# Reworked computation of the per-edge B-norm term and the pipeline schedule of the edge-variance block

A Trainium2 kernel in raw Bass, reviewed for correctness before it was run.

## The reference

~~~python
import numpy as np
import jax
import jax.numpy as jnp
def _softmax(x, axis=-1):
    return jax.nn.softmax(x, axis=axis)
def _gelu(x):
    return jax.nn.gelu(x, approximate=True)
def _silu(x):
    return jax.nn.silu(x)
def _sigmoid(x):
    return jax.nn.sigmoid(x)
def _layernorm(x, axis=-1, eps=1e-05):
    m = jnp.mean(x, axis=axis, keepdims=True)
    v = jnp.var(x, axis=axis, keepdims=True)
    return (x - m) / jnp.sqrt(v + eps)
def _scatter_add(tgt, idx, src, axis=0):
    return tgt.at[idx].add(src)
def _segment_sum(src, seg, n):
    return jax.ops.segment_sum(src, seg, n)
kernel_name = 'mk_adj_seq_d2_adj_r2_e6bbbb'
def setup_inputs(seed: int=0):
    np.random.seed(seed)
    _w = jnp.asarray
    def _rec_inputs():
        import jax
        import jax.numpy as jnp
        _gk = jax.random.key(seed)
        x = -0.0005207 + 1.001 * jax.random.normal(jax.random.fold_in(_gk, 1), (128, 64, 128), jnp.float32)
        _a = jax.random.bernoulli(jax.random.fold_in(_gk, 2), 0.0625, (128, 64, 64))
        _a = jnp.logical_or(_a, jnp.swapaxes(_a, -1, -2))
        _a = jnp.logical_or(_a, jnp.eye(64, dtype=bool))
        _af = _a.astype(jnp.float32)
        _af = _af * jax.random.uniform(jax.random.fold_in(_gk, 3), (128, 64, 64), jnp.float32, 0.05, 0.000488281)
        adj = _af
        return (x, adj)
    x, adj = _rec_inputs()
    def _L0_gnn_setup():
        import jax, jax.numpy as jnp
        import numpy as np
        EPS = 0.001
        key = jax.random.key(seed)
        k1, k2, k3, k4 = jax.random.split(key, 4)
        B, N, F = (8, 1024, 128)
        x = jax.random.normal(k1, (B, N, F), dtype=jnp.float32)
        a = jax.random.uniform(k2, (B, N, N), dtype=jnp.float32) / N
        W = jax.random.normal(k3, (F, F), dtype=jnp.float32) * (1.0 / np.sqrt(F))
        b = jnp.zeros((F,), dtype=jnp.float32)
        gamma = jnp.ones((F,), dtype=jnp.float32)
        beta = jnp.zeros((F,), dtype=jnp.float32)
        return {'x': x, 'a': a, 'W': W, 'b': b, 'gamma': gamma, 'beta': beta}
    _L0_gnn_all = _L0_gnn_setup()
    _L0_gnn_in = {k: v for k, v in _L0_gnn_all.items() if k in ('W', 'b', 'gamma', 'beta')}
    del _L0_gnn_all
    def _L1_gnn_setup():
        import jax, jax.numpy as jnp
        import numpy as np
        B, N, D, H = (32, 64, 128, 128)
        LN_EPS = 1e-05
        def _mlp(x, W1, b1, g, beta, W2, b2):
            h = x @ W1 + b1
            mu = jnp.mean(h, axis=-1, keepdims=True)
            var = jnp.var(h, axis=-1, keepdims=True)
            h = (h - mu) * jax.lax.rsqrt(var + LN_EPS) * g + beta
            h = jax.nn.gelu(h, approximate=False)
            return h @ W2 + b2
        key = jax.random.key(seed)
        ks = jax.random.split(key, 10)
        s = lambda fan_in: 1.0 / np.sqrt(fan_in)
        return {'slots': jax.random.normal(ks[0], (B, N, D), dtype=jnp.float32), 'adjacency': jax.random.uniform(ks[1], (B, N, N), dtype=jnp.float32), 'We1': jax.random.uniform(ks[2], (2 * D, H), minval=-s(2 * D), maxval=s(2 * D), dtype=jnp.float32), 'be1': jnp.zeros((H,), jnp.float32), 'ge': jnp.ones((H,), jnp.float32), 'bge': jnp.zeros((H,), jnp.float32), 'We2': jax.random.uniform(ks[3], (H, D), minval=-s(H), maxval=s(H), dtype=jnp.float32), 'be2': jnp.zeros((D,), jnp.float32), 'Wn1': jax.random.uniform(ks[4], (2 * D, H), minval=-s(2 * D), maxval=s(2 * D), dtype=jnp.float32), 'bn1': jnp.zeros((H,), jnp.float32), 'gn': jnp.ones((H,), jnp.float32), 'bgn': jnp.zeros((H,), jnp.float32), 'Wn2': jax.random.uniform(ks[5], (H, D), minval=-s(H), maxval=s(H), dtype=jnp.float32), 'bn2': jnp.zeros((D,), jnp.float32)}
    _L1_gnn_all = _L1_gnn_setup()
    _L1_gnn_in = {k: v for k, v in _L1_gnn_all.items() if k in ('We1', 'be1', 'ge', 'bge', 'We2', 'be2', 'Wn1', 'bn1', 'gn', 'bgn', 'Wn2', 'bn2')}
    del _L1_gnn_all
    return {'x': x, 'adj': adj, 'L0_gnn_W': _L0_gnn_in['W'], 'L0_gnn_b': _L0_gnn_in['b'], 'L0_gnn_gamma': _L0_gnn_in['gamma'], 'L0_gnn_beta': _L0_gnn_in['beta'], 'L1_gnn_We1': _L1_gnn_in['We1'], 'L1_gnn_be1': _L1_gnn_in['be1'], 'L1_gnn_ge': _L1_gnn_in['ge'], 'L1_gnn_bge': _L1_gnn_in['bge'], 'L1_gnn_We2': _L1_gnn_in['We2'], 'L1_gnn_be2': _L1_gnn_in['be2'], 'L1_gnn_Wn1': _L1_gnn_in['Wn1'], 'L1_gnn_bn1': _L1_gnn_in['bn1'], 'L1_gnn_gn': _L1_gnn_in['gn'], 'L1_gnn_bgn': _L1_gnn_in['bgn'], 'L1_gnn_Wn2': _L1_gnn_in['Wn2'], 'L1_gnn_bn2': _L1_gnn_in['bn2']}
def reference(x, adj, L0_gnn_W, L0_gnn_b, L0_gnn_gamma, L0_gnn_beta, L1_gnn_We1, L1_gnn_be1, L1_gnn_ge, L1_gnn_bge, L1_gnn_We2, L1_gnn_be2, L1_gnn_Wn1, L1_gnn_bn1, L1_gnn_gn, L1_gnn_bgn, L1_gnn_Wn2, L1_gnn_bn2):
    import jax
    import jax.numpy as jnp
    def _L0_gnn_ref(x, a, W, b, gamma, beta):
        import jax, jax.numpy as jnp
        import numpy as np
        EPS = 0.001
        h = jnp.einsum('bnm,bmf->bnf', a, x @ W) + b
        mu = jnp.mean(h, axis=1, keepdims=True)
        var = jnp.var(h, axis=1, keepdims=True)
        hn = (h - mu) * jax.lax.rsqrt(var + EPS) * gamma + beta
        s = hn * jax.nn.sigmoid(hn)
        return s + x
    def _L1_gnn_ref(slots, adjacency, We1, be1, ge, bge, We2, be2, Wn1, bn1, gn, bgn, Wn2, bn2):
        import jax, jax.numpy as jnp
        import numpy as np
        B, N, D, H = (32, 64, 128, 128)
        LN_EPS = 1e-05
        def _mlp(x, W1, b1, g, beta, W2, b2):
            h = x @ W1 + b1
            mu = jnp.mean(h, axis=-1, keepdims=True)
            var = jnp.var(h, axis=-1, keepdims=True)
            h = (h - mu) * jax.lax.rsqrt(var + LN_EPS) * g + beta
            h = jax.nn.gelu(h, approximate=False)
            return h @ W2 + b2
        b, n, d = slots.shape
        ei = jnp.broadcast_to(slots[:, :, None, :], (b, n, n, d))
        ej = jnp.broadcast_to(slots[:, None, :, :], (b, n, n, d))
        edge_feat = jnp.concatenate([ei, ej], axis=-1)
        edge_out = _mlp(edge_feat, We1, be1, ge, bge, We2, be2)
        mask = 1.0 - jnp.eye(n, dtype=slots.dtype)
        w = adjacency * mask
        messages = jnp.einsum('bij,bijd->bid', w, edge_out)
        node_input = jnp.concatenate([slots, messages], axis=-1)
        delta = _mlp(node_input, Wn1, bn1, gn, bgn, Wn2, bn2)
        return slots + delta
    x = _L0_gnn_ref(x, adj, L0_gnn_W, L0_gnn_b, L0_gnn_gamma, L0_gnn_beta)
    x = _L1_gnn_ref(x, adj, L1_gnn_We1, L1_gnn_be1, L1_gnn_ge, L1_gnn_bge, L1_gnn_We2, L1_gnn_be2, L1_gnn_Wn1, L1_gnn_bn1, L1_gnn_gn, L1_gnn_bgn, L1_gnn_Wn2, L1_gnn_bn2)
    return x
_drawn_inputs = setup_inputs
def setup_inputs(seed=0):
    import zlib
    import numpy as np
    out = dict(_drawn_inputs(seed))
    spreads = {'L0_gnn_b': (0.0, 0.8),
     'L0_gnn_gamma': (1.0, 0.2),
     'L0_gnn_beta': (0.0, 0.1),
     'L1_gnn_be1': (0.0, 0.8),
     'L1_gnn_ge': (1.0, 0.6),
     'L1_gnn_bge': (0.0, 0.8),
     'L1_gnn_be2': (0.0, 0.713),
     'L1_gnn_bn1': (0.0, 0.1),
     'L1_gnn_gn': (1.0, 0.2),
     'L1_gnn_bgn': (0.0, 0.27),
     'L1_gnn_bn2': (0.0, 0.1)}
    factors = {}
    for name, (base, spread) in spreads.items():
        noise = np.random.default_rng([zlib.crc32(name.encode()), seed]).standard_normal(out[name].shape)
        drawn = base * np.exp(spread * noise) if base else spread * noise
        out[name] = jnp.asarray(drawn.astype(out[name].dtype))
    for name, factor in factors.items():
        out[name] = (out[name] * factor).astype(out[name].dtype)
    return out
~~~

## The kernel before

This version passed the check below.

Parts that the change does not touch are left out, as marked.

~~~python
from contextlib import ExitStack
import numpy as np
import concourse.bass as bass
from concourse import mybir
F32 = mybir.dt.float32
F32R = mybir.dt.float32r
ACT = mybir.ActivationFunctionType
ALU = mybir.AluOpType
AX = mybir.AxisListType
P = 128
NB = 128
N = 64
D = 128
GB = 4
NG = NB // GB
JH = 2
JW = N // JH
Q = P // JW
T = N // Q
GE = JH * GB * T
CH = 512
NC = NB * N // CH
PAIRS = CH // P
EPS0, EPS1 = 1e-3, 1e-5
C_ID, C_OFF, C_OFFE, C_CEN, C_NB, C_BM, C_ROW, C_SEL = 0, 128, 256, 384, 512, 1024, 1032, 1034
C_ALL = C_SEL + T * P
TB = 4
AW = N // TB
R_B, R_A, R_S, R_C = 0, 2 * JW, 2 * JW + 2 * AW, 2 * JW + 2 * AW + 4 * GB
R_END = R_C + 2
CT = 2
CW = CT * GB * D
CK = JH * T // CT
LAG = 4
RING = 8
OPERAND = {c: (c,) for c in range(GB)}
TURN = 7
def constants():
    c = np.zeros((P, C_ALL), np.float32)
    eye = np.eye(P, dtype=np.float32)
    c[:, C_ID:C_ID + P] = eye
    c[:, C_OFF:C_OFF + P] = 1 - eye
    c[:, C_CEN:C_CEN + P] = eye - 1.0 / D
    e = np.arange(P)
    q, jj = e // JW, e % JW
    for jh in range(JH):
        for g in range(GB):
            for t in range(T):
                c[:, C_OFFE + (jh * GB + g) * T + t] = Q * t + q != JW * jh + jj
    for b in range(2):
        for jh in range(JH):
            c[N * b + JW * jh + jj, C_NB + (b * JH + jh) * P + e] = 1
    for part in range(4):
        for g in range(GB):
            c[R_S + GB * part + g, C_BM + 4 * (part % 2) + g] = 1
    for part in range(2):
        c[R_C + part, C_BM + 4 * part:C_BM + 4 * part + GB] = 1
    c[:R_C, C_ROW], c[R_C:, C_ROW + 1] = 1, 1
    sel = c[:, C_SEL:].reshape(P, T, P)
    sel[R_C:R_END] = 1
    for t in range(T):
        for lo in (0, 1):
            sel[R_B + 2 * jj + lo, t, e] = 1
            sel[R_A + 2 * (Q * (t % (T // TB)) + q) + lo, t, e] = 1
    return c
def steps(eng, n, body, head, tail):
    assert head % 2 == 0 and (n - head - tail) % 2 == 0
    for k in range(head):
        body(k, k % 2, k // 2)
    with eng.Fori(0, (n - head - tail) // 2) as i:
        body(i * 2 + head, 0, i + head // 2)
        body(i * 2 + head + 1, 1, i + head // 2)
    for k in range(n - tail, n):
        body(k, k % 2, k // 2)
def build(nc, x, adj, consts, w, out):
    with ExitStack() as ctx:
        def sb(name, shape, dt=F32):
            return ctx.enter_context(nc.sbuf_tensor(name, shape, dt))
        def sem(name):
            return ctx.enter_context(nc.semaphore(name))
        psum = ctx.enter_context(nc.psum_tensor("psum", [P, 8 * 512], F32))
        bank = [psum[:, 512 * i:512 * i + 512] for i in range(8)]
        x1T = sb("x1T", [P, NB * N])
        hT = sb("hT", [P, NB * N])
        wE = sb("wE", [P, NG * GE])
# ... lines 86 to 106 left out
        adM_d = nc.dram_tensor("adM_d", [NC, P, CH], F32, kind="Internal").ap()
        s_d = nc.dram_tensor("s_d", [NG, JH, 2, GB * T, P], F32, kind="Internal").ap()
        x_d = nc.dram_tensor("x_d", [NG, 2 * P, GB * D], F32, kind="Internal").ap()
# ... lines 110 to 113 left out
        with nc.Block() as block:
# ... lines 115 to 129 left out
            def _(pool):
                for name, c in col_of.items():
                    pool.dma_start(cols[:, c:c + 1], w[name].unsqueeze(1)).then_inc(c_in, 16)
            @block.tensor
            def _(pe):
                pe.wait_ge(w_in, 192)
                pe.wait_ge(c_in, 128)
                pe.matmul(bank[0][:, 0:2], cst[:, C_CEN:C_CEN + P], cols[:, BE1:BE1 + 2], start=True, stop=True).then_inc(w_psum, 1)
                pe.wait_ge(w_cols, 1)
                pe.matmul(bank[1][:, 0:D], cols[:, BE1C:BE1C + 1].broadcast_to([P, P]), ident, start=True, stop=True).then_inc(w_psum, 1)
                pe.matmul(bank[4][:, 0:D], cols[:, BN1C:BN1C + 1].broadcast_to([P, P]), ident, start=True, stop=True)
                pe.transpose(bank[2][:, 0:D], wt["We2"][:], ident)
# ... lines 142 to 144 left out
                pe.matmul(bank[3][:, D:2 * D], turned[:, D:2 * D], wt["Wnb"][:], start=False, stop=True,
                          skip_group_check=True).then_inc(w_psum, 1)
            @block.scalar
            def _(act):
                act.wait_ge(w_in, 192)
                for jh in range(JH):
                    act.copy(pick[jh][0:R_END, :], big[0:R_END, 0:T * P]).then_inc(w_done, 1)
                act.wait_ge(w_row, 6 + 2 * GB)
                act.copy(nodes[1][R_S:R_END, :].rearrange("p (b n) -> p b n", b=TB),
                         big[R_S:R_END, 5400:5400 + GB * D].unsqueeze(1).broadcast_to([R_END - R_S, TB, GB * D]))
            @block.vector
            def _(v):
                v.memset(ones[:], 1.0)
                v.memset(wblk[:], 0.0)
                v.memset(cols[:, EPSC:EPSC + 1], EPS0)
                v.memset(cols[:, EPSC + 1:EPSC + 2], EPS1).then_inc(w_ready, 1)
                v.wait_ge(w_in, 192)
                r = 1
                for i, name in enumerate(("Wa", "Wb", "Wna", "Wnb")):
                    m = cols[:, MEAN4 + i:MEAN4 + i + 1]
                    v.tensor_reduce(m, wt[name][:], AX.X, ALU.add).then_inc(w_ready, 1)
                    v.wait_ge(w_ready, r + 1)
                    v.tensor_scalar(m, m, 1.0 / D, None, ALU.mult).then_inc(w_ready, 1)
                    v.wait_ge(w_ready, r + 2)
                    v.tensor_scalar(wt[name][:], wt[name][:], m, None, ALU.subtract).then_inc(w_ready, 1)
                    r += 3
                v.wait_ge(w_ready, r)
                v.tensor_tensor(wt["Wag"][:], wt["Wa"][:], ge_b[:], ALU.mult)
                v.tensor_tensor(wt["Wbg"][:], wt["Wb"][:], ge_b[:], ALU.mult)
                v.wait_ge(w_psum, 1)
                v.tensor_copy(cols[:, BE1C:BE1C + 2], bank[0][:, 0:2]).then_inc(w_cols, 1)
                v.wait_ge(w_psum, 2)
                v.wait_ge(w_psum, 3)
                v.tensor_copy(turned, bank[2][:, 0:2 * D]).then_inc(w_cols, 1)
                rows = slice(R_S, R_END)
                be1_g, row_b = big[rows, 4800:4800 + D], big[rows, 4600:4600 + D]
                v.tensor_tensor(be1_g, bank[1][rows, 0:D], ge_b[rows, :], ALU.mult).then_inc(w_row, 1)
                v.wait_ge(w_psum, 4)
                v.tensor_copy(bn1_b[:], bank[4][:, 0:D])
                v.tensor_copy(wt["We2"][:], bank[3][:, 0:D])
                v.tensor_copy(be2_b[:], bank[3][:, D:2 * D])
                v.wait_ge(w_row, 1)
                v.tensor_scalar(be1_g, be1_g, cst[rows, C_ROW + 1:C_ROW + 2], None, ALU.mult).then_inc(w_row, 1)
                v.wait_ge(w_row, 2)
                v.scalar_tensor_tensor(out=row_b, in0=bge_b[rows, :], scalar=cst[rows, C_ROW:C_ROW + 1], in1=be1_g,
                                       op0=ALU.mult, op1=ALU.add).then_inc(w_row, 1)
                v.wait_ge(w_row, 3)
                hi, lo, hi_g = big[rows, 5000:5000 + D], big[rows, 5200:5200 + D], big[rows, 5400:5400 + GB * D]
# ... lines 193 to 195 left out
                v.wait_ge(w_row, 5)
                v.tensor_tensor(lo, row_b, hi, ALU.subtract).then_inc(w_row, 1)
                for g in range(GB):
                    v.tensor_scalar(hi_g[:, D * g:D * g + D], hi, cst[rows, C_BM + g:C_BM + g + 1], None, ALU.mult).then_inc(w_row, 1)
                v.wait_ge(w_row, 6 + GB)
                for g in range(GB):
                    v.scalar_tensor_tensor(out=hi_g[:, D * g:D * g + D], in0=lo, scalar=cst[rows, C_BM + 4 + g:C_BM + 5 + g],
                                           in1=hi_g[:, D * g:D * g + D], op0=ALU.mult, op1=ALU.add).then_inc(w_row, 1)
                v.wait_ge(w_row, 6 + 2 * GB)
                v.tensor_copy(nodes[0][rows, :].rearrange("p (b n) -> p b n", b=TB),
# ... lines 206 to 220 left out
        with nc.Block() as block:
            @block.sync
            def _(sp):
                sp.wait_ge(z0, 1)
                for k2 in range(NC // 2):
# ... lines 226 to 228 left out
                    sp.dma_start(hT[:, 2 * CH * k2:2 * CH * k2 + 2 * CH].rearrange("p (c d) -> p c d", d=D),
                                 x_rows[2 * CH * k2:2 * CH * k2 + 2 * CH, :].rearrange("(c p) d -> p c d", p=P)).then_inc(in0[p], 16)
                    for b2 in range(2):
                        sp.dma_start(big[N * b2:N * b2 + N, 2 * CH * p:2 * CH * p + 2 * CH]
                                     .rearrange("p (c b j) -> p c b j", b=2, j=N)[:, :, b2, :],
                                     adj[16 * k2:16 * k2 + 16].rearrange("(c b) i j -> b i c j", b=2)[b2]).then_inc(in0[p], 16)
                    for k in (2 * k2, 2 * k2 + 1):
                        for jh in range(JH):
# ... lines 237 to 239 left out
            def _(pe):
                def turn(k):
                    p = k % 4
                    x_bank, ad_bank, lin_bank = t_banks[k % 2]
# ... lines 244 to 250 left out
                    for jh in range(JH):
                        last = pe.transpose(lin_bank[:, P * jh:P * jh + P], lin[k][:, P * jh:P * jh + P], ident)
                    last.then_inc(t_done, 1)
                def neighbours(k):
                    p = k % 2
# ... lines 256 to 258 left out
                    for c in range(4):
                        last = pe.matmul(bank[3][:, 128 * c:128 * c + 128], xin[k][:, 128 * c:128 * c + 128],
                                         adT[p][:, 128 * c:128 * c + 128], start=True, stop=True)
                    last.then_inc(y_done, 1)
                def product(k):
                    pe.wait_ge(yT_done, k + 1)
                    if k >= 1:
                        pe.wait_ge(hT_done, k)
                    pe.matmul(bank[4][:], wt["W"][:], yT[k % 2], start=True, stop=True).then_inc(h_done, 1)
                for k in range(NC + 2):
                    if k < NC:
# ... lines 270 to 275 left out
            def _(act):
                for k in range(NC + 2):
                    if k < NC:
                        act.wait_ge(t_done, k + 1)
                        act.copy(x1T[:, CH * k:CH * k + CH], t_banks[k % 2][0][:]).then_inc(xT_done, 1)
                    if 1 <= k <= NC:
                        act.wait_ge(adT_done, k)
                        act.dma_start(adM_d[k - 1], adM[(k - 1) % 2]).then_inc(adM_out[(k - 1) % 2], 16)
                        act.wait_ge(y_done, k)
                        if k >= 3:
                            act.wait_ge(h_done, k - 2)
                        act.copy(yT[(k - 1) % 2], bank[3][:]).then_inc(yT_done, 1)
                    if k >= 2:
                        act.wait_ge(h_done, k - 1)
                        act.activation(hT[:, CH * (k - 2):CH * (k - 1)], bank[4][:], ACT.Identity,
                                       bias=cols[:, B0:B0 + 1]).then_inc(hT_done, 1)
                for p in range(2):
                    act.wait_ge(adM_out[p], 16 * (NC // 2))
            @block.vector
            def _(v):
                for k in range(NC + 2):
                    p = k % 2
                    if k < NC:
# ... lines 299 to 306 left out
                        v.tensor_tensor(wE[:, 256 * k:256 * k + 256].rearrange("p (c h r) -> p c h r", c=2, h=JH),
                                        lin_bank[:, 0:256].rearrange("p (h c r) -> p c h r", c=2, h=JH),
                                        cst[:, C_OFFE:C_OFFE + P].rearrange("p (h r) -> p h r", h=JH)
                                        .unsqueeze(1).broadcast_to([P, 2, JH, GB * T]), ALU.mult).then_inc(adT_done, 1)
                    if k >= 2:
                        v.wait_ge(hT_done, k - 1)
                        for b in range(8 * (k - 2), 8 * (k - 1)):
                            last = v.bn_stats(bn[:, 6 * b:6 * b + 6], hT[:, N * b:N * b + N])
                        last.then_inc(bn_done, 1)
            @block.gpsimd
            def _(pool):
                pool.memset(big[:, 0:4 * CH], 0.0).then_inc(z0, 1)
        a_dve, a_var, a_sd = map(sem, ("a_dve", "a_var", "a_sd"))
        with nc.Block() as block:
            @block.vector
            def _(v):
                n = 0
                def then(ins):
                    nonlocal n
                    n += 1
                    ins.then_inc(a_dve, 1)
                    v.wait_ge(a_dve, n)
                st = bn.rearrange("p (b s) -> p b s", s=6)
                me, ve, mo, vo = (st[:, :, i] for i in (1, 2, 4, 5))
                mean, var, tmp = big[:, 0:128], big[:, 128:256], big[:, 256:384]
                scale, shift = sc[:, 0:128], sc[:, 128:256]
                then(v.tensor_tensor(mean, me, mo, ALU.add))
                then(v.tensor_tensor(tmp, me, mo, ALU.subtract))
                then(v.tensor_tensor(tmp, tmp, tmp, ALU.mult))
                then(v.tensor_tensor(var, ve, vo, ALU.add))
                then(v.tensor_scalar(var, var, 1.0 / N, None, ALU.mult))
                then(v.tensor_scalar(mean, mean, 0.5, None, ALU.mult))
                v.scalar_tensor_tensor(out=var, in0=tmp, scalar=0.25, in1=var, op0=ALU.mult, op1=ALU.add).then_inc(a_var, 1)
                v.wait_ge(a_sd, 1)
                then(v.reciprocal(scale, tmp))
                then(v.tensor_scalar(scale, scale, cols[:, GAM:GAM + 1], None, ALU.mult))
                then(v.tensor_tensor(tmp, mean, scale, ALU.mult))
                v.tensor_scalar(shift, tmp, -1.0, cols[:, BET:BET + 1], ALU.mult, ALU.add)
            @block.scalar
            def _(act):
                act.wait_ge(a_var, 1)
                act.activation(big[:, 256:384], big[:, 128:256], ACT.Sqrt, bias=cols[:, EPSC:EPSC + 1]).then_inc(a_sd, 1)
        AT = [big[:, 0 + 512 * i:512 + 512 * i] for i in range(2)]
        BT = [big[:, 1024 + 512 * i:1536 + 512 * i] for i in range(2)]
        A2 = [big[:, 2048 + 512 * i:2560 + 512 * i] for i in range(2)]
        B2 = [big[:, 3072 + 512 * i:3584 + 512 * i] for i in range(2)]
        nbs = [big[:, 4096 + 4 * i:4100 + 4 * i] for i in range(2)]
        b2s = [big[:, 4112 + 16 * i:4128 + 16 * i] for i in range(2)]
        sE = hT[:, 0:NG * GE]
        ab_psum, ab_done, nb_psum, nb_done, gram_done, add_done, var_done, sq_done, st_psum, st_hi, st_done = map(
            sem, ("ab_psum", "ab_done", "nb_psum", "nb_done", "gram_done", "add_done", "var_done", "sq_done",
                  "st_psum", "st_hi", "st_done"))
        s_out = [sem(f"s_out{i}") for i in range(2)]
        hm_done, hn_done, silu_done, x1_done = map(sem, ("hm_done", "hn_done", "silu_done", "x1_done"))
        def store_s(sp, k):
            sp.wait_ge(st_done, 2 * k + 2)
            for part, src in enumerate((Xhi[k % 2], Xlo[k % 2])):
                for jh in range(JH):
                    sp.dma_start(s_d[4 * k:4 * k + 4, jh, part].rearrange("c r e -> r c e"),
                                 src[GB * T * jh:GB * T * (jh + 1), :].bitcast(F32).rearrange("p (c e) -> p c e", e=P)
                                 ).then_inc(s_out[k % 2], 16)
        half = lambda k: slice(256 * (k % 2), 256 * (k % 2) + 256)
        with nc.Block() as block:
            @block.gpsimd
            def _(pool):
                pool.memset(wblk[:], 0.0)
            @block.tensor
            def _(pe):
                def ab(k):
                    pe.wait_ge(x1_done, k + 1)
                    if k >= 2:
                        pe.wait_ge(ab_done, 4 * k - 4)
                    a_bank, b_bank = bank[4 * (k % 2)], bank[4 * (k % 2) + 1]
                    pe.matmul(a_bank[:], wt["Wa"][:], x1T[:, CH * k:CH * k + CH], start=True, stop=True)
                    pe.matmul(b_bank[:], wt["Wb"][:], x1T[:, CH * k:CH * k + CH], start=True, stop=True).then_inc(ab_psum, 1)
                def norms(k, c):
                    ins = pe.matmul(bank[6][:, c:c + 1], B2[k % 2][:, P * c:P * c + P], ones[:, 0:1],
                                    start=(c == 0), stop=True, skip_group_check=True)
                    if c == PAIRS - 1:
                        ins.then_inc(nb_psum, 1)
                def spread(k, n):
                    if n == 0:
                        pe.wait_ge(nb_done, k + 1)
                    o = bank[6][:, 64:80].rearrange("p (c h d b) -> p h b c d", h=JH, d=2, b=2)[:, n % JH, n // JH]
                    ins = pe.matmul(o, cst[:, C_NB + P * n:C_NB + P * n + P], nbs[k % 2].rearrange("p (c d) -> p c d", d=2),
                                    start=(n == 0), stop=True, skip_group_check=True)
                    if n == 3:
                        ins.then_inc(gram_done, 1)
                def gram(k):
                    p = k % 2
                    pe.wait_ge(ab_done, 4 * k + 4)
                    if k >= 2:
                        pe.wait_ge(var_done, k - 1)
                    for gg in range(2):
                        o = bank[2 + p][:, 128 * gg:128 * gg + 128]
                        view = lambda m: m[:, 256 * gg:256 * gg + 256].rearrange("p (g t q) -> p q g t", g=GB, q=Q)
                        for q in range(Q):
                            pe.matmul(o[JW * q:JW * q + JW, :], ones[:, 0:JW],
                                      view(A2[p])[:, q].unsqueeze(1).broadcast_to([P, JH, GB, T]),
                                      start=(gg == 0), stop=False, skip_group_check=True)
                        for jh in range(JH):
                            for g in range(GB):
                                for q in range(Q):
                                    c0 = (jh * GB + g) * T
                                    b0 = 256 * gg + N * g + JW * jh
                                    last = pe.matmul(o[JW * q:JW * q + JW, c0:c0 + T], BT[p][:, b0:b0 + JW],
                                                     view(AT[p])[:, q, g], start=False, stop=True, skip_group_check=True)
                                n, odd = divmod(jh * GB + g, 2)
                                if odd and gg == 0 and k >= 1:
                                    spread(k - 1, n)
                                if odd and gg == 1:
                                    if n == 0 and k >= 1:
                                        pe.wait_ge(add_done, 2 * k - 1)
                                    norms(k, n)
                    if k == NC - 1:
                        for n in range(2 * JH):
                            spread(k, n)
                def turn(k):
                    pe.wait_ge(sq_done, k + 1)
                    if k >= 1:
                        pe.wait_ge(st_done, k)
                    for c in range(2):
                        last = pe.transpose(bank[7][:, 256 * (k % 2) + P * c:256 * (k % 2) + P * c + P],
                                            sE[:, 256 * k + P * c:256 * k + P * c + P], ident)
                    last.then_inc(st_psum, 1)
                for k in range(NC + 4):
                    if k < NC:
                        ab(k)
                    if 1 <= k <= NC:
                        gram(k - 1)
                    if k >= 4:
                        turn(k - 4)
            @block.scalar
            def _(act):
                def silu(k):
                    h = hT[:, CH * k:CH * k + CH]
                    act.wait_ge(hn_done, k + 1)
                    act.activation(h, h, ACT.Silu).then_inc(silu_done, 1)
                silu(0)
                silu(1)
                for k in range(NC + 5):
                    if k < NC:
                        p = k % 2
                        a_bank, b_bank = bank[4 * p], bank[4 * p + 1]
                        act.wait_ge(ab_psum, k + 1)
                        if k >= 2:
                            act.wait_ge(nb_psum, k - 1)
                        act.mul(AT[p], a_bank[:], 2.0).then_inc(ab_done, 1)
                        act.activation(A2[p], a_bank[:], ACT.Square).then_inc(ab_done, 1)
                        act.activation(BT[p], b_bank[:], ACT.Identity, bias=cols[:, BE1C:BE1C + 1]).then_inc(ab_done, 1)
                        act.activation(B2[p], b_bank[:], ACT.Square, bias=cols[:, BE1C:BE1C + 1]).then_inc(ab_done, 1)
                    if k >= 5:
                        batch = (k - 5) // 2
                        act.wait_ge(st_psum, k - 4)
                        if batch >= 2:
                            act.wait_ge(s_out[batch % 2], 64 * (batch // 2))
                        act.copy(Xhi[batch % 2][:, half(k - 5)], bank[7][:, half(k - 5)]).then_inc(st_hi, 1)
                    if 3 <= k <= NC + 2:
                        act.wait_ge(var_done, k - 2)
                        act.activation(sE[:, 256 * (k - 3):256 * (k - 2)], rE[:, 256 * (k - 3):256 * (k - 2)], ACT.Sqrt,
                                       bias=cols[:, EPSC + 1:EPSC + 2]).then_inc(sq_done, 1)
                    if k + 2 < NC:
                        silu(k + 2)
            @block.vector
            def _(v):
                def normalise(k):
                    h = hT[:, CH * k:CH * k + CH].rearrange("p (b n) -> p b n", n=N)
                    nb = CH // N
                    scale, shift = (sc[:, 128 * i + nb * k:128 * i + nb * k + nb].unsqueeze(2).broadcast_to([P, nb, N]) for i in range(2))
                    v.tensor_tensor(h, h, scale, ALU.mult).then_inc(hm_done, 1)
                    v.wait_ge(hm_done, k + 1)
                    v.tensor_tensor(h, h, shift, ALU.add).then_inc(hn_done, 1)
                def add_x(k):
                    c = slice(CH * k, CH * k + CH)
                    v.wait_ge(silu_done, k + 1)
                    v.tensor_tensor(x1T[:, c], x1T[:, c], hT[:, c], ALU.add).then_inc(x1_done, 1)
                for k in range(3):
                    normalise(k)
                add_x(0)
                add_x(1)
                for k in range(NC + 4):
                    if k + 2 < NC:
                        add_x(k + 2)
                    if k + 3 < NC:
                        normalise(k + 3)
                    if k >= 4:
                        batch = (k - 4) // 2
                        v.wait_ge(st_hi, k - 3)
                        v.tensor_tensor(Xlo[batch % 2][:, half(k - 4)], bank[7][:, half(k - 4)],
                                        Xhi[batch % 2][:, half(k - 4)].bitcast(F32), ALU.subtract).then_inc(st_done, 1)
                    if k < NC:
                        c = slice(256 * k, 256 * k + 256)
                        v.wait_ge(nb_psum, k + 1)
                        v.tensor_copy(nbs[k % 2], bank[6][:, 0:PAIRS]).then_inc(nb_done, 1)
                        v.wait_ge(gram_done, k + 1)
                        b2 = bank[6][:, 64:80]
                        v.tensor_copy(b2s[k % 2], b2).then_inc(add_done, 1)
                        v.wait_ge(add_done, 2 * k + 1)
                        v.tensor_tensor(rE[:, c].rearrange("p (c t) -> p c t", t=T),
                                        bank[2 + k % 2][:, 0:256].rearrange("p (c t) -> p c t", t=T),
                                        b2s[k % 2].unsqueeze(2).broadcast_to([P, 2 * JH * GB, T]), ALU.add).then_inc(add_done, 1)
                        v.wait_ge(add_done, 2 * k + 2)
                        v.tensor_scalar(rE[:, c], rE[:, c], 1.0 / D, 0.0, ALU.mult, ALU.max).then_inc(var_done, 1)
                    if 2 <= k <= NC + 1:
                        v.wait_ge(sq_done, k - 1)
                        v.reciprocal(rE[:, 256 * (k - 2):256 * (k - 1)], sE[:, 256 * (k - 2):256 * (k - 1)])
            @block.sync
            def _(sp):
                for k in range(NC // 2 - 1):
                    store_s(sp, k)
        gsT = hT
        z = [big[:, CW * i:CW * i + CW] for i in range(RING)]
        hbuf = [psum[:, CW * i:CW * i + CW] for i in range(2)]
        psS, psX, psT = bank[4:6], bank[6], bank[7]
        op_in = [sem(f"op_in{i}") for i in range(JH)]
        x_out = sem("x_out")
        (x1s_ready, x_psum, xf_ready, x_lo, w_blk, h_ready, z_ready, g_ready, sum_done, gs_ready,
         gsT_psum, gsT_ready) = map(sem, ("x1s_ready", "x_psum", "xf_ready", "x_lo", "w_blk", "h_ready", "z_ready",
                                          "g_ready", "sum_done", "gs_ready", "gsT_psum", "gsT_ready"))
        def chunk(c):
            return c // (CK // JH), CT * (c % (CK // JH))
        with nc.Block() as block:
            @block.sync
            def _(sp):
                def load(g, par):
                    sp.wait_ge(x_lo, g + 1)
                    sp.dma_start(x_d[bass.ds(g, 1)].rearrange("o (p h) n -> (o p) h n", h=2),
                                 X2[par][:].bitcast(F32).rearrange("p (h n) -> p h n", h=2)).then_inc(x_out, 16)
                    for jh in range(JH):
                        if not (isinstance(g, int) and g < 1):
                            sp.wait_ge(h_ready, g * CK + (CK // JH * (jh + 1) - CK))
                        elif jh == 0:
                            sp.wait_ge(s_out[0], 64)
                        for part in range(2):
                            r0 = R_S + 2 * GB * part
                            sp.dma_start(pick[jh][r0:r0 + 2 * GB, :].bitcast(F32),
                                         s_d[bass.ds(g, 1), jh, part].rearrange("o (g t) e -> o g (t e)", g=GB)
                                         .broadcast_to([2, GB, T * P])).then_inc(op_in[jh], 16)
                        if jh == 0:
                            sp.wait_ge(x_out, g * 16 + 16)
# ... lines 547 to 549 left out
                        sp.dma_start(nodes[jh][R_B:R_A, :].bitcast(F32).rearrange("p (b n) -> p b n", b=TB),
                                     x_d[bass.ds(g, 1), b0:b0 + 2 * JW].rearrange("o p n -> (o p) n")
                                     .unsqueeze(1).broadcast_to([2 * JW, TB, GB * D])).then_inc(op_in[jh], 16)
                load(0, 0)
                store_s(sp, NC // 2 - 1)
# ... lines 555 to 560 left out
            LOADS = 4 * 16
            @block.gpsimd
            def _(pool):
# ... lines 564 to 567 left out
                def split(g, par):
                    pool.wait_ge(xf_ready, g + 1)
                    pool.tensor_tensor(Xlo[par], Xf[:], Xhi[par].bitcast(F32), ALU.subtract).then_inc(x_lo, 1)
                    pool.wait_ge(x_lo, g + 1)
                def weights(g, jh):
# ... lines 573 to 575 left out
                    for q in range(Q):
# ... lines 577 to 581 left out
                        pool.wait_ge(w_blk, g * (2 * Q) + (Q * jh + q + 1))
                def group(g, par, last=False):
                    weights(g, 0)
                    if not last:
# ... lines 586 to 596 left out
            def _(pe):
                def operand(g, a):
# ... lines 599 to 606 left out
                    if a == GB - 1:
                        ins.then_inc(x_psum, 1)
                def gather(g, c):
                    jh, t0 = chunk(c)
# ... lines 611 to 615 left out
                    for j in range(CT):
                        t = t0 + j
                        tb = t // (T // TB)
                        ins = pe.matmul(hbuf[c % 2][:, GB * D * j:GB * D * j + GB * D], pick[jh][0:R_END, P * t:P * t + P],
                                        nodes[jh][0:R_END, GB * D * tb:GB * D * tb + GB * D], start=True, stop=True)
                    ins.then_inc(h_ready, 1)
                def weigh(g, par, c):
                    jh, t0 = chunk(c)
# ... lines 624 to 628 left out
                    for j in range(CT):
                        t = t0 + j
                        hf = t // 8
                        for a in range(GB):
                            blk = ((jh * GB + a) * T + t) * 32
                            ins = pe.matmul(psS[par][32 * a:32 * a + 32, D * hf:D * hf + D], wblk[:, blk:blk + 32],
                                            z[c % RING][:, GB * D * j + D * a:GB * D * j + D * a + D],
                                            start=(c == 0 and j == 0), stop=(jh == 1 and t % 8 == 7), skip_group_check=True)
                    ins.then_inc(sum_done, 1)
                def turn(g):
                    pe.wait_ge(gs_ready, g + 1)
                    if not (isinstance(g, int) and g < 1):
                        pe.wait_ge(gsT_ready, g)
                    for hf in range(2):
                        ins = pe.transpose(psT[:, P * hf:P * hf + P], gs[:, D * hf:D * hf + D], ident)
                    ins.then_inc(gsT_psum, 1)
                def group(g, par, first=False, last=False):
                    for c in range(CK):
                        gather(g, c)
# ... lines 648 to 667 left out
            def _(v):
                def group(g, par, half):
                    for c in range(CK):
                        jh, t0 = chunk(c)
# ... lines 672 to 676 left out
                        v.tensor_tensor(z[c % RING].rearrange("p (t g f) -> p t g f", g=GB, f=D),
                                        hbuf[c % 2].rearrange("p (t g f) -> p t g f", g=GB, f=D),
                                        r.unsqueeze(3).broadcast_to([P, CT, GB, D]), ALU.mult).then_inc(z_ready, 1)
                steps(v, NG, group, 2, 0)
            @block.scalar
            def _(act):
                def sums(g, par):
                    act.wait_ge(sum_done, g * CK + CK)
                    if not (isinstance(g, int) and g < 1):
                        act.wait_ge(gsT_psum, g)
                    act.copy(gs[:], psS[par][:, 0:2 * D]).then_inc(gs_ready, 1)
                def keep(g):
                    act.wait_ge(gsT_psum, g + 1)
                    for hf in range(2):
                        dst = gsT[:, bass.ds(g * (GB * N), GB * N)].rearrange("p (g h t q) -> p h g q t", g=GB, h=2, q=Q)[:, hf]
                        ins = act.copy(dst, psT[:, P * hf:P * hf + P].rearrange("p (g q t) -> p g q t", g=GB, q=Q))
                    ins.then_inc(gsT_ready, 1)
                def operand(g, par):
                    act.wait_ge(x_psum, g + 1)
# ... lines 696 to 701 left out
                    act.copy(Xf[:], psX[:])
                    act.copy(Xhi[par], psX[:]).then_inc(xf_ready, 1)
                def group(g, par, first=False, last=False):
                    for c in range(CK):
                        act.wait_ge(z_ready, g * CK + (c + 1))
# ... lines 707 to 727 left out
        with nc.Block() as block:
# ... lines 729 to 735 left out
            def _(pe):
                for k in range(NC):
# ... lines 738 to 740 left out
                    for c in range(PAIRS):
# ... lines 742 to 745 left out
                        last = pe.matmul(o, adm[k % 4][:, P * c:P * c + P], be2_b[:], start=False, stop=True, skip_group_check=True)
                    last.then_inc(n_psum, 1)
            @block.vector
            def _(v):
                for k in range(NC):
                    v.wait_ge(n_psum, k + 1)
                    v.tensor_tensor(hc[:, CH * k:CH * k + CH].rearrange("p (c d) -> p c d", d=D),
                                    bank[k % 2][:].rearrange("p (c d) -> p c d", d=D),
                                    bn1_b[:].unsqueeze(1).broadcast_to([P, PAIRS, D]), ALU.add).then_inc(n_done, 1)
                    v.wait_ge(n_done, k + 1)
                    for c in range(PAIRS * k, PAIRS * k + PAIRS):
                        last = v.bn_stats(stats[:, 6 * c:6 * c + 6], hc[:, D * c:D * c + D])
                last.then_inc(ln_step, 1)
                v.wait_ge(ln_step, 1)
                me, ve, mo, vo = (stats.rearrange("p (b s) -> p b s", s=6)[:, :, i] for i in (1, 2, 4, 5))
                v.tensor_tensor(lnt, me, mo, ALU.subtract)
                v.tensor_tensor(lnv, ve, vo, ALU.add).then_inc(ln_step, 1)
                v.wait_ge(ln_step, 2)
                v.tensor_tensor(lnt, lnt, lnt, ALU.mult)
                v.tensor_scalar(lnv, lnv, 1.0 / D, None, ALU.mult).then_inc(ln_step, 1)
                v.wait_ge(ln_step, 3)
                v.scalar_tensor_tensor(out=lnv, in0=lnt, scalar=0.25, in1=lnv, op0=ALU.mult, op1=ALU.add).then_inc(ln_var, 1)
# ... lines 768 to 850 left out
NAMES = ["L0_gnn_W", "L0_gnn_b", "L0_gnn_gamma", "L0_gnn_beta", "L1_gnn_We1", "L1_gnn_be1", "L1_gnn_ge", "L1_gnn_bge",
         "L1_gnn_We2", "L1_gnn_be2", "L1_gnn_Wn1", "L1_gnn_bn1", "L1_gnn_gn", "L1_gnn_bgn", "L1_gnn_Wn2", "L1_gnn_bn2"]
def kernel(**inputs):
# ... lines 854 to 858 left out
    ap = {n: nc.dram_tensor(n, a.shape, mybir.dt.from_np(a.dtype), kind="ExternalInput").ap() for n, a in arrays.items()}
    out = nc.dram_tensor("out", (NB, N, D), F32, kind="ExternalOutput").ap()
# ... lines 861 to 864 left out
~~~

## The change

The edge variance needs the squared norm of each B column, laid out on partition e = 32q + jj. The old code built it with four narrow matmuls, a copy, and four selection matmuls against a 512-column constant. The new code sums B2 over features on every partition with an all-ones stationary operand, keeps only the partition's own column with a 32-column constant, and reduces on the vector engine. This removes a PE-to-vector-to-PE round trip, so the square root, transpose, split and reciprocal stages each run one trip earlier.

~~~diff
--- before.py
+++ after.py
@@ -21,9 +21,9 @@
 CH = 512
 NC = NB * N // CH
 PAIRS = CH // P
 EPS0, EPS1 = 1e-3, 1e-5
-C_ID, C_OFF, C_OFFE, C_CEN, C_NB, C_BM, C_ROW, C_SEL = 0, 128, 256, 384, 512, 1024, 1032, 1034
+C_ID, C_OFF, C_OFFE, C_CEN, C_JJ, C_BM, C_ROW, C_SEL = 0, 128, 256, 384, 512, 544, 552, 554
 C_ALL = C_SEL + T * P
 TB = 4
 AW = N // TB
 R_B, R_A, R_S, R_C = 0, 2 * JW, 2 * JW + 2 * AW, 2 * JW + 2 * AW + 4 * GB
@@ -46,11 +46,9 @@
     for jh in range(JH):
         for g in range(GB):
             for t in range(T):
                 c[:, C_OFFE + (jh * GB + g) * T + t] = Q * t + q != JW * jh + jj
-    for b in range(2):
-        for jh in range(JH):
-            c[N * b + JW * jh + jj, C_NB + (b * JH + jh) * P + e] = 1
+    c[e, C_JJ + jj] = 1
     for part in range(4):
         for g in range(GB):
             c[R_S + GB * part + g, C_BM + 4 * (part % 2) + g] = 1
     for part in range(2):
@@ -349,13 +347,13 @@
         AT = [big[:, 0 + 512 * i:512 + 512 * i] for i in range(2)]
         BT = [big[:, 1024 + 512 * i:1536 + 512 * i] for i in range(2)]
         A2 = [big[:, 2048 + 512 * i:2560 + 512 * i] for i in range(2)]
         B2 = [big[:, 3072 + 512 * i:3584 + 512 * i] for i in range(2)]
-        nbs = [big[:, 4096 + 4 * i:4100 + 4 * i] for i in range(2)]
+        own = big[:, 4608:4608 + CH]
         b2s = [big[:, 4112 + 16 * i:4128 + 16 * i] for i in range(2)]
         sE = hT[:, 0:NG * GE]
-        ab_psum, ab_done, nb_psum, nb_done, gram_done, add_done, var_done, sq_done, st_psum, st_hi, st_done = map(
-            sem, ("ab_psum", "ab_done", "nb_psum", "nb_done", "gram_done", "add_done", "var_done", "sq_done",
+        ab_psum, ab_done, nb_psum, jj_done, nb_done, gram_done, add_done, var_done, sq_done, st_psum, st_hi, st_done = map(
+            sem, ("ab_psum", "ab_done", "nb_psum", "jj_done", "nb_done", "gram_done", "add_done", "var_done", "sq_done",
                   "st_psum", "st_hi", "st_done"))
         s_out = [sem(f"s_out{i}") for i in range(2)]
         hm_done, hn_done, silu_done, x1_done = map(sem, ("hm_done", "hn_done", "silu_done", "x1_done"))
         def store_s(sp, k):
@@ -378,24 +376,18 @@
                         pe.wait_ge(ab_done, 4 * k - 4)
                     a_bank, b_bank = bank[4 * (k % 2)], bank[4 * (k % 2) + 1]
                     pe.matmul(a_bank[:], wt["Wa"][:], x1T[:, CH * k:CH * k + CH], start=True, stop=True)
                     pe.matmul(b_bank[:], wt["Wb"][:], x1T[:, CH * k:CH * k + CH], start=True, stop=True).then_inc(ab_psum, 1)
-                def norms(k, c):
-                    ins = pe.matmul(bank[6][:, c:c + 1], B2[k % 2][:, P * c:P * c + P], ones[:, 0:1],
-                                    start=(c == 0), stop=True, skip_group_check=True)
-                    if c == PAIRS - 1:
-                        ins.then_inc(nb_psum, 1)
-                def spread(k, n):
-                    if n == 0:
-                        pe.wait_ge(nb_done, k + 1)
-                    o = bank[6][:, 64:80].rearrange("p (c h d b) -> p h b c d", h=JH, d=2, b=2)[:, n % JH, n // JH]
-                    ins = pe.matmul(o, cst[:, C_NB + P * n:C_NB + P * n + P], nbs[k % 2].rearrange("p (c d) -> p c d", d=2),
-                                    start=(n == 0), stop=True, skip_group_check=True)
-                    if n == 3:
-                        ins.then_inc(gram_done, 1)
                 def gram(k):
                     p = k % 2
                     pe.wait_ge(ab_done, 4 * k + 4)
+                    if k >= 1:
+                        pe.wait_ge(jj_done, k)
+                    for gg in range(2):
+                        last = pe.matmul(bank[6][:, 256 * gg:256 * gg + 256], ones[:],
+                                         B2[p][:, 256 * gg:256 * gg + 256].rearrange("p (g h j) -> p h g j", g=GB, h=JH),
+                                         start=(gg == 0), stop=True, skip_group_check=True)
+                    last.then_inc(nb_psum, 1)
                     if k >= 2:
                         pe.wait_ge(var_done, k - 1)
                     for gg in range(2):
                         o = bank[2 + p][:, 128 * gg:128 * gg + 128]
@@ -409,63 +401,54 @@
                                 for q in range(Q):
                                     c0 = (jh * GB + g) * T
                                     b0 = 256 * gg + N * g + JW * jh
                                     last = pe.matmul(o[JW * q:JW * q + JW, c0:c0 + T], BT[p][:, b0:b0 + JW],
-                                                     view(AT[p])[:, q, g], start=False, stop=True, skip_group_check=True)
-                                n, odd = divmod(jh * GB + g, 2)
-                                if odd and gg == 0 and k >= 1:
-                                    spread(k - 1, n)
-                                if odd and gg == 1:
-                                    if n == 0 and k >= 1:
-                                        pe.wait_ge(add_done, 2 * k - 1)
-                                    norms(k, n)
-                    if k == NC - 1:
-                        for n in range(2 * JH):
-                            spread(k, n)
+                                              view(AT[p])[:, q, g], start=False, stop=True, skip_group_check=True)
+                    last.then_inc(gram_done, 1)
                 def turn(k):
                     pe.wait_ge(sq_done, k + 1)
                     if k >= 1:
                         pe.wait_ge(st_done, k)
                     for c in range(2):
                         last = pe.transpose(bank[7][:, 256 * (k % 2) + P * c:256 * (k % 2) + P * c + P],
                                             sE[:, 256 * k + P * c:256 * k + P * c + P], ident)
                     last.then_inc(st_psum, 1)
-                for k in range(NC + 4):
+                for k in range(NC + 3):
                     if k < NC:
                         ab(k)
                     if 1 <= k <= NC:
                         gram(k - 1)
-                    if k >= 4:
-                        turn(k - 4)
+                    if k >= 3:
+                        turn(k - 3)
             @block.scalar
             def _(act):
                 def silu(k):
                     h = hT[:, CH * k:CH * k + CH]
                     act.wait_ge(hn_done, k + 1)
                     act.activation(h, h, ACT.Silu).then_inc(silu_done, 1)
                 silu(0)
                 silu(1)
-                for k in range(NC + 5):
+                for k in range(NC + 4):
                     if k < NC:
                         p = k % 2
                         a_bank, b_bank = bank[4 * p], bank[4 * p + 1]
                         act.wait_ge(ab_psum, k + 1)
                         if k >= 2:
-                            act.wait_ge(nb_psum, k - 1)
+                            act.wait_ge(gram_done, k - 1)
                         act.mul(AT[p], a_bank[:], 2.0).then_inc(ab_done, 1)
                         act.activation(A2[p], a_bank[:], ACT.Square).then_inc(ab_done, 1)
                         act.activation(BT[p], b_bank[:], ACT.Identity, bias=cols[:, BE1C:BE1C + 1]).then_inc(ab_done, 1)
                         act.activation(B2[p], b_bank[:], ACT.Square, bias=cols[:, BE1C:BE1C + 1]).then_inc(ab_done, 1)
-                    if k >= 5:
-                        batch = (k - 5) // 2
-                        act.wait_ge(st_psum, k - 4)
+                    if 2 <= k <= NC + 1:
+                        act.wait_ge(var_done, k - 1)
+                        act.activation(sE[:, 256 * (k - 2):256 * (k - 1)], rE[:, 256 * (k - 2):256 * (k - 1)], ACT.Sqrt,
+                                       bias=cols[:, EPSC + 1:EPSC + 2]).then_inc(sq_done, 1)
+                    if k >= 4:
+                        batch = (k - 4) // 2
+                        act.wait_ge(st_psum, k - 3)
                         if batch >= 2:
                             act.wait_ge(s_out[batch % 2], 64 * (batch // 2))
-                        act.copy(Xhi[batch % 2][:, half(k - 5)], bank[7][:, half(k - 5)]).then_inc(st_hi, 1)
-                    if 3 <= k <= NC + 2:
-                        act.wait_ge(var_done, k - 2)
-                        act.activation(sE[:, 256 * (k - 3):256 * (k - 2)], rE[:, 256 * (k - 3):256 * (k - 2)], ACT.Sqrt,
-                                       bias=cols[:, EPSC + 1:EPSC + 2]).then_inc(sq_done, 1)
+                        act.copy(Xhi[batch % 2][:, half(k - 4)], bank[7][:, half(k - 4)]).then_inc(st_hi, 1)
                     if k + 2 < NC:
                         silu(k + 2)
             @block.vector
             def _(v):
@@ -483,34 +466,36 @@
                 for k in range(3):
                     normalise(k)
                 add_x(0)
                 add_x(1)
-                for k in range(NC + 4):
+                for k in range(NC + 3):
+                    if k < NC:
+                        c = slice(256 * k, 256 * k + 256)
+                        v.wait_ge(nb_psum, k + 1)
+                        v.tensor_tensor(own.rearrange("p (c j) -> p c j", j=JW), bank[6][:].rearrange("p (c j) -> p c j", j=JW),
+                                        cst[:, C_JJ:C_JJ + JW].unsqueeze(1).broadcast_to([P, CH // JW, JW]), ALU.mult).then_inc(jj_done, 1)
+                        v.wait_ge(jj_done, k + 1)
+                        v.tensor_reduce(b2s[k % 2], own.rearrange("p (c j) -> p c j", j=JW), AX.X, ALU.add).then_inc(nb_done, 1)
                     if k + 2 < NC:
                         add_x(k + 2)
                     if k + 3 < NC:
                         normalise(k + 3)
-                    if k >= 4:
-                        batch = (k - 4) // 2
-                        v.wait_ge(st_hi, k - 3)
-                        v.tensor_tensor(Xlo[batch % 2][:, half(k - 4)], bank[7][:, half(k - 4)],
-                                        Xhi[batch % 2][:, half(k - 4)].bitcast(F32), ALU.subtract).then_inc(st_done, 1)
+                    if k >= 3:
+                        batch = (k - 3) // 2
+                        v.wait_ge(st_hi, k - 2)
+                        v.tensor_tensor(Xlo[batch % 2][:, half(k - 3)], bank[7][:, half(k - 3)],
+                                        Xhi[batch % 2][:, half(k - 3)].bitcast(F32), ALU.subtract).then_inc(st_done, 1)
                     if k < NC:
-                        c = slice(256 * k, 256 * k + 256)
-                        v.wait_ge(nb_psum, k + 1)
-                        v.tensor_copy(nbs[k % 2], bank[6][:, 0:PAIRS]).then_inc(nb_done, 1)
                         v.wait_ge(gram_done, k + 1)
-                        b2 = bank[6][:, 64:80]
-                        v.tensor_copy(b2s[k % 2], b2).then_inc(add_done, 1)
-                        v.wait_ge(add_done, 2 * k + 1)
+                        v.wait_ge(nb_done, k + 1)
                         v.tensor_tensor(rE[:, c].rearrange("p (c t) -> p c t", t=T),
                                         bank[2 + k % 2][:, 0:256].rearrange("p (c t) -> p c t", t=T),
                                         b2s[k % 2].unsqueeze(2).broadcast_to([P, 2 * JH * GB, T]), ALU.add).then_inc(add_done, 1)
-                        v.wait_ge(add_done, 2 * k + 2)
+                        v.wait_ge(add_done, k + 1)
                         v.tensor_scalar(rE[:, c], rE[:, c], 1.0 / D, 0.0, ALU.mult, ALU.max).then_inc(var_done, 1)
-                    if 2 <= k <= NC + 1:
-                        v.wait_ge(sq_done, k - 1)
-                        v.reciprocal(rE[:, 256 * (k - 2):256 * (k - 1)], sE[:, 256 * (k - 2):256 * (k - 1)])
+                    if 1 <= k <= NC:
+                        v.wait_ge(sq_done, k)
+                        v.reciprocal(rE[:, 256 * (k - 1):256 * k], sE[:, 256 * (k - 1):256 * k])
             @block.sync
             def _(sp):
                 for k in range(NC // 2 - 1):
                     store_s(sp, k)
~~~

## The check

The check is the build for the chip, then a run in the instruction-level simulator with its race detector on. The run must end, and the outputs must be finite and agree with the reference within bounds. The ways it can end:

A. it passes
B. a data race: two accesses to the same memory (SBUF, PSUM or DRAM) that nothing orders, a PSUM bank conflict among them
C. a semaphore race: a wait that different increments can meet, or an increment or clear that is not ordered with a wait and can change what the wait sees
D. deadlock or hang: instructions wait on each other for ever, whether the build finds the cycle, the simulator stops, or the run times out
E. NaN or inf turns up in an output or on the way
F. wrong values: finite, but they differ from the reference by more than the check allows
G. a read of memory that was never written or still holds another tile's data, or an access out of bounds
H. the build refuses the kernel: no space, an operand or instruction that the hardware rules do not allow, or a check of the builder such as low-precision accumulation
I. the chip stops the program with an error

## The review, before the run

**Layout of the new term.** `B2[p]` columns are 256·gg + 64·g + 32·h + j. The view `"p (g h j) -> p h g j"` streams them as 128·h + 32·g + j, so bank 6 holds 256·gg + 128·h + 32·g + j. Reducing each run of 32 gives index 8·gg + 4·h + g. The gram result uses `c0 = (jh * GB + g) * T` plus 128·gg, which is the same index over t. The mask `c[e, C_JJ + jj] = 1` keeps j = e % 32, matching the row `JW*q + j` of the gram output. The other products are zero times finite values, so the reduce adds no rounding error.

**Constants.** C_JJ is 512..543, C_BM 544..551, C_ROW 552..553 and C_SEL 554. Nothing overlaps, and `C_ALL` follows.

**Bank 6.** The gg=0 matmul has `start=True` and clears the written bits of the whole bank on all four quadrants. The gg=1 matmul then overwrites its own 256 columns; the Trainium skill's PSUM page gives this rule, and the old `norms` relied on it. All 512 columns are written before the vector engine reads them. The read waits on `nb_psum` k+1, and the next write waits on `jj_done` k, which the reading `tensor_tensor` itself increments.

**own and b2s.** `own` has one buffer at 4608..5119, clear of B2 (to 4095) and b2s (4112..4143). The setup rows index `big` up to 5911, so it is in range. The reduce waits on `jj_done`. The next overwrite comes after `v.wait_ge(nb_done, k + 1)`, so the same-engine reuse is closed. `b2s[k%2]` is rewritten two trips later, after `add_done`.

**AT, BT, A2, B2.** The scalar engine rewrites them at trip k after `gram_done` k-1. That increment sits on the final matmul of gram(k-2), after the norm matmuls. `ab_done` still gets four per trip, against waits of 4k+4 and 4k-4.

**Banks 2, 3 and 7.** gram(k) waits for `var_done` k-1, so the add of k-2 has finished reading. turn(k) waits for `st_done` k, so both readers of the previous half have finished.

**sE aliases hT.** Square root k-2 now runs at scalar trip k and writes hT chunk (k-2)//2. The scalar engine has already passed `ab_psum` k+1, which implies `x1_done` k+1. Every add through chunk k has therefore read hT, and the earlier square root is safe.

**Deadlock.** Vector trip k needs these from the other engines:
- `nb_psum` k+1 and `gram_done` k+1, from PE trip k+1. Its ab(k+1) needs the add made in vector trip k-1.
- `silu_done` k+3, from scalar trip k.
- `st_hi` k-2 and `sq_done` k, from scalar trip k+1.

Scalar trip k+1 needs `ab_psum` k+2, `gram_done` k, `var_done` k (vector trip k-1) and turn(k-3) (PE trip k). turn(k-3) needs `sq_done` k-2 and `st_done` k-3, both older. No cycle appears.

The start also works. Vector trip 0 needs only the prologue adds and scalar trip 0. Vector trip 1 needs square root 0, which waits for `var_done` 1 from vector trip 0.

**Tail, NC = 16.** PE trips reach 18, so turn reaches 15. Scalar trips reach 19, so Xhi reaches half 15. Vector trips reach 18, so Xlo reaches half 15, and the reciprocal reaches chunk 15 at trip 16. `st_done` ends at 16, as the final store expects. Each store adds 64 to `s_out`, matching `64 * (batch // 2)`.

**Operand rules.** The mask multiply has one PSUM input and all operands start at partition 0. A multi-dimensional moving view into a flat output was already used by the A2 gram matmul. The output stays inside one bank.

**Least trusted place.** `ones[:]` must be exactly 128 columns, and its allocation is not shown. The old slice `ones[:, 0:JW]` suggests it is wider than 32. A wrong width would be refused at build. Next comes any live alias of `big` at 4608, such as `sc`, also not shown; later blocks overwrite all of `big` with `z`, so long-lived tensors are elsewhere.

A 88%, B 3%, C 1%, D 2%, E 0.5%, F 2%, G 0.5%, H 2.5%, I 0.5%

Forecast: A

## The result

The version passed the check.

## Which parts matter

Each of these was run through the same check:

- the change without its part at lines 453 to 467 (from `act.wait_ge(nb_psum, k - 1)`) of the kernel before: deadlocked ("DeadlockException: Deadlock detected! / simulate(): machine quiescent with 10 timeline(s) still parked — deadlock: /   core 0 I-1363: parked on DeviceAcquire { device: Engine { engine: PE, component: WAIT_STAGE }, role: OTHER, parts: DeviceParts { mask: 65535, mode: 0 } }")

## Why

NC is 16, and the run with the whole change passed, so the schedule, the layout and the numbers hold in the simulator. One run shows directly that the schedule depends on the scalar part of the change.

**The scalar hunk is needed.** Without the part from `act.wait_ge(nb_psum, k - 1)` on, the scalar engine keeps the old depths. Half k-5 goes into `Xhi` at trip k, and the square root of chunk k-3 comes at the same trip. The other engines are already one trip shallower, and the run deadlocked.

By hand, the cycle closes as follows.
- PE trip 4 runs `ab(4)`, `gram(3)` and then `turn(1)`, which executes `pe.wait_ge(st_done, k)` with k = 1. `ab(5)` comes after it, in PE trip 5.
- Vector trip 3 holds the `Xlo` subtraction that raises `st_done` to 1. Before that subtraction it executes `v.wait_ge(st_hi, k - 2)`, which needs 1.
- The old scalar code raises `st_hi` to 1 only in trip 5. That trip begins with `act.wait_ge(ab_psum, k + 1)`, which needs 6, and the sixth increment is `ab(5)`.

So PE waits for vector, vector for scalar, and scalar for a matmul behind PE's own wait. The message shows a timeline parked on PE's wait stage, which fits this cycle, but it does not name the semaphore.

**Why the new scalar order escapes.** `Xhi` now takes half k-4 at trip k, so `st_hi` reaches 1 in scalar trip 4. That trip needs `ab_psum` 5, from `ab(4)`, which stands before `turn(1)` in the same PE trip. In general vector trip k needs PE only as far as `gram(k)` in PE trip k+1, and `turn(k-2)` follows that. The margin is less than one trip: `ab(k+1)` and `turn(k-2)` stand in the same PE trip, and one scalar trip later deadlocks.

**Bank 6.** PE writes all 512 columns and raises `nb_psum` on the second matmul. The vector `tensor_tensor` that reads the bank raises `jj_done` itself, and `pe.wait_ge(jj_done, k)` stands before the next write. The same order also follows from other waits: for k up to 14, `ab(k+1)` stands before that write and its `x1_done` wait needs an add that vector issues after it has waited on `jj_done` k, and for k = 15 `turn(12)` waits for a `st_done` raised in vector trip 14, after the read. The `jj_done` wait states the order directly; its removal was not run.

**`add_done`.** It now rises once per trip, and the wait became `v.wait_ge(add_done, k + 1)`. The old `2 * k + 2` would ask for 2 on trip 0 when only 1 can arrive, so vector would park (not run).

**AT, A2, BT, B2.** The old `nb_psum` increment came after the last gram matmul. It now comes before them, so the scalar wait moved to `gram_done`. `ab(k)` follows `gram(k-2)` in PE order, so `ab_psum` k+1 already implies that those matmuls finished, given the in-order completion stated in the Trainium skill's TensorE page. The runs do not show whether the old wait alone would pass the race detector, since the only run that kept it deadlocked.

**Layout.** The moving view puts (h, g, j) into bank 6, so the reduce yields index 8·gg + 4·h + g. That equals the order of `c0 = (jh * GB + g) * T`. Without the `p h g j` rearrange, the terms would meet the wrong gram columns and the values would be wrong (not run).

**Reuse of `own` and `b2s`.** Vector waits for `nb_done` k+1 before the next write of `own`. It passes `add_done` k+1 before `b2s[k % 2]` returns two trips later.

**Not settled.** No run isolates the new mask, the constant offsets or `jj_done`; only their joint success is known. Nothing here shows whether the rework is faster.

## On a chip

No chip run is shown, so timing and any speed gain are open. On trn2 two engines on one PSUM bank and quadrant at once raise an error, according to the Trainium skill's PSUM page; that banks 2, 3, 6 and 7 avoid this rests on the semaphores in the code.

## The review in hindsight

The forecast was right. The deciding step was the trip-by-trip deadlock trace, above all "`st_hi` k-2 and `sq_done` k, from scalar trip k+1", together with the check that the PE work this needs is already reached. That distance is what the run with the old scalar code breaks: there `st_hi` k-2 comes one scalar trip later, and the deadlock follows.

The trace closed `turn(k-3)` for a general k, and one step on the same reasoning covers `turn(k-2)`, which sits at the end of PE trip k+1 and waits for `st_done` k-2 from vector trip k itself. It is safe because `ab(k+1)` and `gram(k)` stand before it, but it is the wait that the old scalar code leaves unmet in the cycle traced above. The least trust went to the width of `ones` and to aliases of `big`, which the passing run clears, rather than to this margin.

## What to carry to other kernels

When a software pipeline shared by several engines is made one stage shallower, recheck every engine's stage offset against the others; here, leaving the scalar engine at the old depth deadlocked. For each late-stage wait, list what stands behind it in the same engine's program order and check that no other engine needs it to satisfy the wait. When a semaphore's increments per trip change or its increment moves to an earlier instruction, recount every wait on it and ask again what it still proves.
